# A change to a kernel

A Trainium2 kernel in Tile for eight cores. Each change is traced through the code before it is run; then its result is given, and at the end why.

## The inputs

From the reference program:

~~~python
kernel_name = 'mk_perceiver_d1_seqx_r2_476550'
~~~

The reference program's inputs, by name, type and shape, before any split over the cores:

~~~text
x: bfloat16 [1, 512, 512]
ctx_1024: bfloat16 [1, 8192, 512]
L0_xattn_in_proj_weight: bfloat16 [1536, 512]
L0_xattn_in_proj_bias: bfloat16 [1536]
L0_xattn_out_proj_weight: bfloat16 [512, 512]
L0_xattn_out_proj_bias: bfloat16 [512]
L0_attn_in_proj_weight: bfloat16 [1536, 512]
L0_attn_in_proj_bias: bfloat16 [1536]
L0_attn_out_proj_weight: bfloat16 [512, 512]
L0_attn_out_proj_bias: bfloat16 [512]
L0_ffn_W_gate: bfloat16 [512, 8]
L0_ffn_W_in: bfloat16 [8, 512, 2048]
L0_ffn_b_in: bfloat16 [8, 2048]
L0_ffn_W_out: bfloat16 [8, 2048, 512]
L0_ffn_b_out: bfloat16 [8, 512]
~~~

## The kernel

This version passes the check below. Parts that the changes do not touch are left out, as marked.

~~~python
from concourse import mybir
import concourse.bass as bass
F32 = mybir.dt.float32
BF = mybir.dt.bfloat16
I32 = mybir.dt.int32
U32 = mybir.dt.uint32
AF = mybir.ActivationFunctionType
OP = mybir.AluOpType
AX = mybir.AxisListType
ET = mybir.EngineType
PSUM = bass.MemoryType.PSUM
GROUPS = [list(range(8))]
SCALE = 1.0 / float(32.0 ** 0.5)
EPS = 1e-5
BIG = 4096.0
def input_shard_spec():
    return {}
def kernel(tc, ins, outs):
    nc = tc.nc
    V, A, G, T, S = nc.vector, nc.scalar, nc.gpsimd, nc.tensor, nc.sync
    xw = ins["L0_xattn_in_proj_weight"]
    xbias = ins["L0_xattn_in_proj_bias"]
    ctx = ins["ctx_1024"][0]
    x_in = ins["x"][0]
    with (
        tc.tile_pool(name="cst", bufs=1) as cst,
        tc.tile_pool(name="wk", bufs=2) as wk,
        tc.tile_pool(name="ps", bufs=1, space=PSUM) as ps,
    ):
        def psS():
            return ps.tile([128, 3, 512], F32, tag="S", name="S", bufs=2)
        def psM():
            return ps.tile([128, 512], F32, tag="M", name="M", bufs=1)
        def psMb():
            return ps.tile([128, 8, 128], BF, tag="M", name="Mb", bufs=1)
        def psA():
            return ps.tile([128, 512], F32, tag="acc", name="acc", bufs=1)
        iotaJ = cst.tile([128, 128], F32, name="iotaJ")
        G.iota(iotaJ[:], [[1, 128]], base=0, channel_multiplier=0, allow_small_or_imprecise_dtypes=True)
        iotaP = cst.tile([128, 1], F32, name="iotaP")
        G.iota(iotaP[:], [[0, 1]], base=0, channel_multiplier=1, allow_small_or_imprecise_dtypes=True)
        mhalf = cst.tile([128, 1], F32, name="mhalf")
        G.memset(mhalf[:], -0.5)
        onesb = cst.tile([128, 128], BF, name="onesb")
        V.memset(onesb[:], 1.0)
        Vaug = cst.tile([128, 8, 16, 33], BF, name="Vaug")
        G.memset(Vaug[:, :, :, 32:33], 1.0)
        payA = cst.tile([128, 3, 528], BF, name="payA")
        pay3 = cst.tile([128, 532], BF, name="pay3")
        G.memset(pay3[:, 528:532], 0.0)
        xs = cst.tile([128, 4, 512], BF, name="xs")
        WkT = cst.tile([128, 4, 512], BF, name="WkT")
        WqT = cst.tile([128, 4, 512], BF, name="WqT")
        WvT = cst.tile([128, 4, 512], BF, name="WvT")
        cT = cst.tile([128, 4, 1024], BF, name="cT")
        bqk = cst.tile([128, 2, 4], BF, name="bqk")
        bv_bc = cst.tile([128, 512], BF, name="bv_bc")
        with tc.manual_schedule(engines={ET.SP, ET.Activation}):
            S.dma_start_transpose(WkT[:, :, 0:128], xw[512:640, :])
            A.dma_start(out=xs[:, 0], in_=x_in[0:128, :])
            S.dma_start_transpose(WqT[:, :, 0:128], xw[0:128, :])
            A.dma_start(out=xs[:, 1], in_=x_in[128:256, :])
            pid_s = S.partition_id()
            S.dma_start_transpose(cT[:, :, 0:512], ctx[bass.ds(pid_s * 1024, 512), :])
            A.dma_start(out=bqk[:], in_=xbias[0:1024].rearrange("(s c p) -> p s c", p=128, s=2), allow_slow_non_contiguous=True)
            S.dma_start_transpose(cT[:, :, 512:1024], ctx[bass.ds(pid_s * 1024 + 512, 512), :])
            A.dma_start(out=xs[:, 2:4], in_=x_in[256:512, :].rearrange("(t p) e -> p t e", p=128))
            A.dma_start(out=bv_bc[:], in_=xbias[1024:1536].unsqueeze(0).to_broadcast([128, 512]))
            dmy = cst.tile([1, 1], F32, name="dmy")
            A.activation(dmy[:], onesb[0:1, 0:1], AF.Exp)
            S.dma_start_transpose(WvT[:], xw[1024:1536, :])
            S.dma_start_transpose(WkT[:, :, 128:512], xw[640:1024, :])
            S.dma_start_transpose(WqT[:, :, 128:512], xw[128:512, :])
            Wo2Tr = cst.tile([128, 4, 64], BF, name="Wo2Tr")
            S.dma_start_transpose(Wo2Tr[:], ins["L0_attn_out_proj_weight"][bass.ds(pid_s * 64, 64), :])
            xT = wk.tile([128, 4, 512], BF, name="xT", tag="bigB", bufs=1)
            S.dma_start_transpose(xT[:], x_in[:, :])
            WoT = cst.tile([128, 4, 512], BF, name="WoT")
            S.dma_start_transpose(WoT[:], ins["L0_xattn_out_proj_weight"][:, :])
            xs48 = cst.tile([48, 512], BF, name="xs48")
            for t in range(3):
                S.dma_start(out=xs48[16 * t:16 * t + 16, :], in_=x_in[bass.ds(pid_s * 16 + 128 * t, 16), :])
            Wv2 = cst.tile([128, 4, 512], BF, name="Wv2")
            aw = ins["L0_attn_in_proj_weight"].rearrange("(c j t d) e -> t j d c e", t=3, d=32, j=4)[2]
            ab = ins["L0_attn_in_proj_bias"].rearrange("(c j t d) -> t j d c", t=3, d=32, j=4)[2]
            bv2 = cst.tile([128, 4], BF, name="bv2")
            for j in range(4):
                S.dma_start(out=Wv2[32 * j:32 * j + 32, :], in_=aw[j])
            bo_col = cst.tile([128, 4], BF, name="bo_col")
            S.dma_start(out=bo_col[:], in_=ins["L0_xattn_out_proj_bias"].rearrange("(c p) -> p c", p=128), allow_slow_non_contiguous=True)
            Won = wk.tile([128, 4, 512], BF, name="Won", tag="bigA", bufs=1)
# ... lines 92 to 94 left out
            Wo2n = wk.tile([128, 4, 512], BF, name="Wo2n", bufs=1)
            S.dma_start(out=Wo2n[:], in_=ins["L0_attn_out_proj_weight"].rearrange("(c p) v -> p c v", p=128))
            bo2_col = cst.tile([128, 4], BF, name="bo2_col")
            S.dma_start(out=bo2_col[:], in_=ins["L0_attn_out_proj_bias"].rearrange("(c p) -> p c", p=128), allow_slow_non_contiguous=True)
            bo2r = cst.tile([1, 64], BF, name="bo2r")
            S.dma_start(out=bo2r[:], in_=ins["L0_attn_out_proj_bias"][bass.ds(pid_s * 64, 64)].unsqueeze(0))
            bo_row = cst.tile([1, 512], BF, name="bo_row")
            S.dma_start(out=bo_row[:], in_=ins["L0_xattn_out_proj_bias"][:].unsqueeze(0))
            Wg = cst.tile([128, 4, 8], BF, name="Wg")
            S.dma_start(out=Wg[:], in_=ins["L0_ffn_W_gate"].rearrange("(c p) e -> p c e", p=128))
            rowb = cst.tile([1, 512], BF, name="rowb")
            S.dma_start(out=rowb[:], in_=ins["L0_ffn_b_out"][bass.ds(pid_s, 1), :])
            b_in = cst.tile([1, 2048], BF, name="b_in")
            S.dma_start(out=b_in[:], in_=ins["L0_ffn_b_in"][bass.ds(pid_s, 1), :])
            Win = cst.tile([128, 4, 2048], BF, name="Win")
            S.dma_start(out=Win[:], in_=ins["L0_ffn_W_in"][bass.ds(pid_s, 1)].rearrange("o (c p) m -> p (o c) m", p=128))
            Wout = cst.tile([128, 16, 512], BF, name="Wout")
            S.dma_start(out=Wout[:], in_=ins["L0_ffn_W_out"][bass.ds(pid_s, 1)].rearrange("o (m p) d -> p (o m) d", p=128))
        pid_v = V.partition_id()
        def rsqrt(var, n):
            v = wk.tile([128, n], F32, name="rs_v", tag=f"rs_v{n}")
            V.tensor_scalar(v[:], var, EPS, None, OP.add)
            yi = wk.tile([128, n], I32, name="rs_i", tag=f"rs_i{n}")
            V.tensor_scalar(yi[:], v[:].bitcast(I32), -0.5, float(0x5F3759DF), OP.mult, OP.add)
            y = yi[:].bitcast(F32)
            for _ in range(2):
                t = wk.tile([128, n], F32, name="rs_t", tag=f"rs_t{n}")
                if n == 1:
                    V.scalar_tensor_tensor(t[:], y, v[:], y, OP.mult, OP.mult)
                else:
                    V.tensor_tensor(t[:], y, y, OP.mult)
                    V.tensor_tensor(t[:], t[:], v[:], OP.mult)
                V.tensor_scalar(t[:], t[:], -0.5, 1.5, OP.mult, OP.add)
                y2 = wk.tile([128, n], F32, name="rs_y", tag=f"rs_y{n}", bufs=3)
                V.tensor_tensor(y2[:], y, t[:], OP.mult)
                y = y2[:]
            return y
        def layernorm(dst, src, pool=False):
            st = wk.tile([128, 6], F32, name="bn_s", bufs=4)
            V.bn_stats(st[:], src)
            mv = wk.tile([128, 2], F32, name="bn_m", bufs=4)
            V.bn_aggr(mv[:], st[:])
            if pool:
                ve = wk.tile([128, 1], F32, name="bn_e", bufs=4)
                V.tensor_scalar(ve[:], mv[:, 1:2], EPS, None, OP.add)
                rt = wk.tile([128, 1], F32, name="bn_r", bufs=4)
                G.tensor_tensor(rt[:], ve[:], mhalf[:], OP.pow)
# ... lines 142 to 145 left out
        def transpose4(src, name, eng=None):
            pt = psMb()
            for c in range(4):
                T.transpose(pt[:, c], src[:, c * 128:(c + 1) * 128], ident[:])
            dst = wk.tile([128, 4, 128], BF, name=name)
            V.tensor_copy(dst[:], pt[:, 0:4])
            return dst
        xnT = cst.tile([128, 4, 512], BF, name="xnT")
        KT = cst.tile([128, 4, 1024], BF, name="KT")
        QT = cst.tile([128, 4, 512], BF, name="QT")
        xn = {}
        def ln_x(t):
            xn[t] = wk.tile([128, 512], BF, name="xn", bufs=4)
            layernorm(xn[t][:], xs[:, t], pool=True)
        def tr_x(t):
            pt = psMb()
            for c in range(4):
                T.transpose(pt[:, c], xn[t][:, c * 128:(c + 1) * 128], ident[:])
            V.tensor_copy(xnT[:, :, t * 128:(t + 1) * 128], pt[:, 0:4])
        def k_proj(g, n):
            m = psM()
            for c in range(4):
                T.matmul(m[:], lhsT=WkT[:, c, g * 128:(g + 1) * 128], rhs=cT[:, c, n * 512:(n + 1) * 512], start=(c == 0), stop=(c == 3))
                if c < 3:
                    yield
            V.tensor_scalar(KT[:, g, n * 512:(n + 1) * 512], m[:], bqf[:, 1, g:g + 1], None, OP.add)
        def q_proj(g, q0, q1):
            m = psM()
            n = (q1 - q0) * 128
            for c in range(4):
                T.matmul(m[:, 0:n], lhsT=WqT[:, c, g * 128:(g + 1) * 128], rhs=xnT[:, c, q0 * 128:q1 * 128], start=(c == 0), stop=(c == 3))
                if c < 3:
                    yield
            V.tensor_scalar(QT[:, g, q0 * 128:q1 * 128], m[:, 0:n], bqf[:, 0, g:g + 1], None, OP.add)
        last_pro = [None]
        def after(ins, prev, why):
            tc.add_manual_dep(ins.ins, prev.ins.name, mybir.DependencyInfo(mybir.DependencyClass.NoSync, mybir.DependencyReason.DATA), reason=why)
        def v_proj(g, n):
            m = psM()
            for k in range(4):
                kt = n * 4 + k
                for c in range(4):
                    mm = T.matmul(m[:, k * 128:(k + 1) * 128], lhsT=cT[:, c, kt * 128:(kt + 1) * 128], rhs=WvT[:, c, g * 128:(g + 1) * 128], start=(c == 0), stop=(c == 3))
                if k < 3:
                    yield
            V.tensor_tensor(Vaug[:, n * 4:n * 4 + 4, 4 * g:4 * g + 4, 0:32], m[:].rearrange("p (k h d) -> p k h d", d=32, h=4),
                            bv_bc[:, g * 128:(g + 1) * 128].rearrange("p (h d) -> p h d", d=32).unsqueeze(1).to_broadcast([128, 4, 4, 32]), OP.add)
        NA = 3
        banksA = [(g, kt, j) for g in range(4) for kt in range(8) for j in range(4)]
        banksB = [(g, hf, j) for g in range(4) for hf in range(2) for j in range(4)]
        units = [(0, banksA[i:i + 3]) for i in range(0, 128, 3)] + [(1, banksB[i:i + 3]) for i in range(0, 32, 3)]
        nA = 43
        accs = [None]
        def emit_qk(u):
            s = psS()
            ph, bk = units[u]
            n = len(bk)
            p = wk.tile([128, 3, 512], BF, name="P", bufs=4)
            if ph == 0:
                for b, (g, kt, j) in enumerate(bk):
                    T.matmul(s[:, b, 0:384], lhsT=KT[32 * j:32 * j + 32, g, kt * 128:(kt + 1) * 128], rhs=QT[32 * j:32 * j + 32, g, 0:384], start=True, stop=True)
                A.activation(p[:, 0:n, 0:384], s[:, 0:n, 0:384], AF.Exp, scale=SCALE)
            else:
                for kt in range(4):
                    for b, (g, hf, j) in enumerate(bk):
                        k0 = (hf * 4 + kt) * 128
                        T.matmul(s[:, b, kt * 128:(kt + 1) * 128], lhsT=KT[32 * j:32 * j + 32, g, k0:k0 + 128],
                                 rhs=QT[32 * j:32 * j + 32, g, 384:512], start=True, stop=True)
                A.activation(p[:, 0:n], s[:, 0:n], AF.Exp, scale=SCALE)
            return p
        def emit_av(p, b, ph, bank):
            g, k, j = bank
            if k == 0 and j == 0:
                accs[0] = psA()
            ac = accs[0]
            if ph == 0:
                for qb in range(3):
                    T.matmul(ac[:, (qb * 4 + j) * 33:(qb * 4 + j + 1) * 33], lhsT=p[:, b, qb * 128:(qb + 1) * 128], rhs=Vaug[:, k, 4 * g + j, :],
                             start=(k == 0 and j == 0 and qb == 0), stop=(k == 7 and j == 3 and qb == 2), skip_group_check=True)
                if k == 7 and j == 3:
                    av = ac[:, 0:396].rearrange("p (q h d) -> p q h d", d=33, h=4)
                    V.tensor_copy(payA[:, :, g * 128:(g + 1) * 128].rearrange("p q (h d) -> p q h d", d=32), av[:, :, :, 0:32])
                    V.tensor_copy(payA[:, :, 512 + 4 * g:516 + 4 * g], av[:, :, :, 32])
                    if g == 3:
                        reduce_own()
                    return True
                return False
            for kt in range(4):
                T.matmul(ac[:, j * 33:(j + 1) * 33], lhsT=p[:, b, kt * 128:(kt + 1) * 128], rhs=Vaug[:, k * 4 + kt, 4 * g + j, :],
                         start=(k == 0 and j == 0 and kt == 0), stop=(k == 1 and j == 3 and kt == 3), skip_group_check=True)
            if k == 1 and j == 3:
                av = ac[:, 0:132].rearrange("p (h d) -> p h d", d=33)
                ev = (lambda o, i: A.copy(o, i)) if g == 3 else (lambda o, i: V.tensor_copy(o, i))
                ev(pay3[:, g * 128:(g + 1) * 128].rearrange("p (h d) -> p h d", d=32), av[:, :, 0:32])
                ev(pay3[:, 512 + 4 * g:516 + 4 * g], av[:, :, 32])
                return True
            return False
        parts = {}
        def exchange(out, src, **pat):
            read = [src] if "reduce" in pat else []
            with tc.collective(replica_groups=GROUPS, shared_outs=[out], shared_ins=read, sems=1) as cc:
                (r,) = cc.sems
                n = cc.remote_dma_broadcast_einops(out, src, remote_sem=r, **pat)
                cc.wait_inc(r, n, acquire=[out], acquire_for_writing=read)
        own8 = []
        def reduce_own():
            own8.append(cst.tile([48, 528], BF, name="own8"))
            exchange(own8[0][:], payA[:], reduce="R (S a) t f -> S (t a) f", op=OP.add)
        payW = cst.tile([128, 6, 64], BF, name="payW")
        payB = cst.tile([128, 3, 64], BF, name="payB")
        base48 = cst.tile([48, 8, 64], BF, name="base48")
        WcTr = cst.tile([128, 4, 64], BF, name="WcTr")
        allW = cst.tile([128, 8, 6, 64], BF, name="allW")
        def center_v(c):
            if True:
                st = wk.tile([128, 6], F32, name="bn_s", bufs=4)
                V.bn_stats(st[:], Wv2[:, c])
                mv = wk.tile([128, 2], F32, name="bn_m", bufs=4)
                V.bn_aggr(mv[:], st[:])
                V.tensor_scalar(Wv2[:, c], Wv2[:, c], mv[:, 0:1], None, OP.subtract)
        def w_comb():
            m = psM()
            for ec in range(4):
                for c in range(4):
                    T.matmul(m[:, ec * 64:(ec + 1) * 64], lhsT=Wv2[:, c, ec * 128:(ec + 1) * 128], rhs=Wo2Tr[:, c, :], start=(c == 0), stop=(c == 3))
            for c in range(4):
                T.matmul(m[:, 256:320], lhsT=bv2[:, c:c + 1].to_broadcast([128, 128]), rhs=Wo2Tr[:, c, :], start=(c == 0), stop=False)
            T.matmul(m[:, 256:320], lhsT=onesb[0:1, :], rhs=bo2r[:], start=False, stop=True)
            V.tensor_copy(WcTr[:], m[:, 0:256].rearrange("p (c f) -> p c f", f=64))
            V.tensor_copy(payW[:, 5], m[:, 256:320])
        def g_comb():
            m = psM()
            for hc in range(4):
# ... lines 279 to 290 left out
        GX = cst.tile([128, 4, 32], BF, name="GX")
        TH = cst.tile([128, 4, 16], BF, name="TH")
        GO = cst.tile([128, 4, 32], BF, name="GO")
        lgx = cst.tile([128, 2, 2, 8], F32, name="lgx")
        x48T = cst.tile([128, 4, 48], BF, name="x48T")
        bcw = cst.tile([128, 8], F32, name="bcw")
        def hilo(dst, both, shape, name):
            f = wk.tile(shape, F32, name=name, bufs=1)
            V.tensor_reduce(f[:], both, AX.X, OP.add)
            V.tensor_copy(dst[0], f[:])
            V.tensor_tensor(dst[1], f[:], dst[0], OP.subtract)
        def gate1():
            m = psM()
            for c in range(4):
                T.matmul(m[:, 0:8], lhsT=onesb[:], rhs=Wg[:, c, :], start=(c == 0), stop=(c == 3))
            mean = wk.tile([128, 8], F32, name="wgm", bufs=1)
            V.tensor_scalar(mean[:], m[:, 0:8], 1.0 / 512, None, OP.mult)
            f = wk.tile([128, 4, 8], F32, name="wgf", bufs=1)
            V.tensor_tensor(f[:], Wg[:], mean[:].unsqueeze(1).to_broadcast([128, 4, 8]), OP.subtract)
            V.tensor_copy(GX[:, :, 0:8], f[:])
            V.tensor_tensor(GX[:, :, 8:16], f[:], GX[:, :, 0:8], OP.subtract)
        def gate2():
            m = psM()
            for vc in range(4):
                for c in range(4):
                    T.matmul(m[:, vc * 16:(vc + 1) * 16], lhsT=Wo2n[:, c, vc * 128:(vc + 1) * 128], rhs=GX[:, c, 0:16], start=(c == 0), stop=(c == 3))
            hilo((TH[:, :, 0:8], TH[:, :, 8:16]), m[:, 0:64].rearrange("p (v i e) -> p v e i", e=8, i=2), [128, 4, 8], "thf")
        def gate3():
            m = psM()
            for ec in range(4):
                for c in range(4):
                    T.matmul(m[:, ec * 16:(ec + 1) * 16], lhsT=Wv2[:, c, ec * 128:(ec + 1) * 128], rhs=TH[:, c, :], start=(c == 0), stop=(c == 3))
            for c in range(4):
                T.matmul(m[:, 64:80], lhsT=bv2[:, c:c + 1].to_broadcast([128, 128]), rhs=TH[:, c, :], start=(c == 0), stop=False)
            for c in range(4):
                T.matmul(m[:, 64:80], lhsT=bo2_col[:, c:c + 1].to_broadcast([128, 128]), rhs=GX[:, c, 0:16], start=False, stop=(c == 3))
            hilo((GX[:, :, 16:24], GX[:, :, 24:32]), m[:, 0:64].rearrange("p (v i e) -> p v e i", e=8, i=2), [128, 4, 8], "gxf")
            V.tensor_reduce(bcw[:], m[:, 64:80].rearrange("p (i e) -> p e i", i=2), AX.X, OP.add)
        def gate4():
            m = psM()
            for hc in range(4):
                for c in range(4):
                    T.matmul(m[:, hc * 32:(hc + 1) * 32], lhsT=Won[:, c, hc * 128:(hc + 1) * 128], rhs=GX[:, c, :], start=(c == 0), stop=(c == 3))
            for t in range(2):
# ... lines 335 to 337 left out
                for c in range(4):
                    T.matmul(m[0:n, 128 + t * 32:128 + (t + 1) * 32], lhsT=bo_col[:, c:c + 1].to_broadcast([128, n]), rhs=GX[:, c, :], start=False, stop=(c == 3))
            gd = GO[:].rearrange("p h (k i e) -> p (h k) i e", k=2, i=2)
            hilo((gd[:, :, 0, :], gd[:, :, 1, :]), m[:, 0:128].rearrange("p (h i e) -> p h e i", i=2, e=8), [128, 8, 8], "gof")
            for t in range(2):
                n = 48 if t == 0 else 128
                V.tensor_reduce(lgx[0:n, t], m[0:n, 128 + t * 32:160 + t * 32].rearrange("p (k i e) -> p k e i", k=2, i=2), AX.X, OP.add)
                V.tensor_tensor(lgx[0:n, t, 0, :], lgx[0:n, t, 0, :], bcw[0:n], OP.add)
        def x48_tr():
            pt = psMb()
            for c in range(4):
                T.transpose(pt[:, c, 0:48], xs48[:, c * 128:(c + 1) * 128], ident[0:48, 0:48])
            V.tensor_copy(x48T[:], pt[:, 0:4, 0:48])
        payX = cst.tile([48, 780], F32, name="payX")
        allX = cst.tile([128, 3, 780], F32, name="allX")
        x2_3 = cst.tile([128, 512], F32, name="x2_3")
        x2n_3 = cst.tile([128, 512], BF, name="x2n_3")
        mask_3 = cst.tile([128, 8], BF, name="mask_3")
        comb_3 = cst.tile([128, 8], F32, name="comb_3")
# ... lines 357 to 360 left out
        posm = cst.tile([128, 4, 8], F32, name="posm")
        sel = cst.tile([128, 4, 128], BF, name="sel")
        def rs(var):
            n = var.shape[0]
            ve = wk.tile([n, 1], F32, name=f"bn_e{n}", bufs=4)
            V.tensor_scalar(ve[:], var, EPS, None, OP.add)
            rt = wk.tile([n, 1], F32, name=f"bn_r{n}", bufs=4)
            G.tensor_tensor(rt[:], ve[:], mhalf[0:n], OP.pow)
            return rt[:]
        def stats(src):
            n = src.shape[0]
            st = wk.tile([n, 6], F32, name=f"bn_s{n}", bufs=4)
            V.bn_stats(st[:], src)
            mv = wk.tile([n, 2], F32, name=f"bn_m{n}", bufs=4)
            V.bn_aggr(mv[:], st[:])
            return mv
        def x1_mm(xps, n, oT, res):
            T.matmul(xps, lhsT=onesb[0:1, 0:n], rhs=bo_row[:], start=True, stop=False)
            T.matmul(xps, lhsT=ident[0:n, 0:n], rhs=res, start=False, stop=False)
            for c in range(4):
                T.matmul(xps, lhsT=oT[:, c, :], rhs=WoT[:, c, :], start=False, stop=(c == 3))
        def u_mm(m, n, oT, base):
            T.matmul(m, lhsT=ident[0:n, 0:n], rhs=base, start=True, stop=False)
            for c in range(4):
                T.matmul(m, lhsT=oT[:, c, :], rhs=allW[:, :, c, :], start=False, stop=(c == 3))
        def g_mm(g, n, oT):
            for c in range(4):
                T.matmul(g[0:n, 0:32], lhsT=oT[:, c, :], rhs=GO[:, c, :], start=(c == 0), stop=(c == 3))
        def mk_x1b(x1b, xps, n):
            V.tensor_tensor(x1b.rearrange("p (r f) -> p r f", f=64), xps.rearrange("p (r f) -> p r f", f=64), allW[0:n, :, 5, :], OP.add)
        def logits(g, n, lx, r1, mdst):
            ab = wk.tile([n, 2, 8], F32, name=f"ab{n}", bufs=1)
            V.tensor_reduce(ab[:], g[0:n, 0:32].rearrange("p (k i e) -> p k e i", k=2, i=2), AX.X, OP.add)
            V.tensor_tensor(ab[:], ab[:], lx, OP.add)
            lg = wk.tile([n, 8], F32, name=f"lg{n}", bufs=1)
            V.scalar_tensor_tensor(lg[:], ab[:, 1, :], r1, ab[:, 0, :], OP.mult, OP.add)
            mx = wk.tile([n, 8], F32, name=f"mx{n}", bufs=1)
            V.max(mx[:], lg[:])
            V.tensor_scalar(mdst, lg[:], mx[:, 1:2], None, OP.is_ge)
            return lg, mx
        def weights(lg, mx, r2, msk, cdst, n):
            sm = wk.tile([n, 1], F32, name=f"sm{n}", bufs=1)
            V.tensor_tensor(sm[:], mx[:, 0:1], mx[:, 1:2], OP.add)
            ar = wk.tile([n, 8], F32, name=f"ar{n}", bufs=1)
            V.tensor_scalar(ar[:], lg[:], 2.0, sm[:], OP.mult, OP.subtract)
            V.tensor_scalar(ar[:], ar[:], r2, 0.5, OP.mult, OP.mult)
            th = wk.tile([n, 8], F32, name=f"th{n}", bufs=1)
            A.activation(th[:], ar[:], AF.Tanh)
            V.tensor_scalar(th[:], th[:], 0.5, 0.5, OP.mult, OP.add)
            V.tensor_tensor(cdst, th[:], msk, OP.mult)
        def positions(qbs):
            p = psA()
            off = wk.tile([128, len(qbs), 8], F32, name=f"off{len(qbs)}", bufs=1)
            for i, qb in enumerate(qbs):
                second = qb % 2 == 1
                T.matmul(p[:, i * 8:i * 8 + 8], lhsT=tri[:], rhs=mask[qb], start=True, stop=not second)
                if second:
                    T.matmul(p[:, i * 8:i * 8 + 8], lhsT=onesb[:], rhs=mask[qb - 1], start=False, stop=True)
                V.tensor_scalar(off[:, i], mask[qb], -BIG, BIG, OP.mult, OP.add)
            V.tensor_tensor(posm[:, qbs[0]:qbs[0] + len(qbs)], p[:, 0:8 * len(qbs)].rearrange("p (i e) -> p i e", e=8), off[:], OP.add)
            for qb in qbs:
                V.tensor_scalar(sel[:, qb], iotaJ[:], posm[:, qb, bass.ds(pid_v, 1)], None, OP.is_equal)
        def chain_own():
            ov = own8[0]
            rl = wk.tile([48, 16], F32, name="rl48", bufs=1)
            V.reciprocal(rl[:], ov[:, 512:528])
            on = wk.tile([48, 512], BF, name="on", bufs=1)
            V.tensor_tensor(on[:].rearrange("p (h d) -> p h d", d=32), ov[:, 0:512].rearrange("p (h d) -> p h d", d=32), rl[:].unsqueeze(2).to_broadcast([48, 16, 32]), OP.mult)
            yield 1
            pt = psMb()
            for c in range(4):
                T.transpose(pt[:, c, 0:48], on[:, c * 128:(c + 1) * 128], ident[0:48, 0:48])
            oT = wk.tile([128, 4, 48], BF, name="oT48", bufs=1)
            V.tensor_copy(oT[:], pt[:, 0:4, 0:48])
            yield 1
            m = psM()
            xps = m[0:48, :]
            x1_mm(xps, 48, oT, xs48[:])
            yield 1
            mv = stats(xps)
            r1 = rs(mv[:, 1:2])
            x1b = wk.tile([48, 512], F32, name="x1b48", tag="x1b", bufs=1)
            mk_x1b(x1b[:], xps, 48)
            yield 1
            m = psM()
            u_mm(m[0:48, :], 48, oT, base48[:])
            yield 1
            x2o = payX[:, 0:512]
            V.scalar_tensor_tensor(x2o, m[0:48, :], r1, x1b[:], OP.mult, OP.add)
            g = psM()
            g_mm(g, 48, oT)
            mo = payX[:, 768:772].bitcast(BF)
            lg, mx = logits(g, 48, lgx[0:48, 0], r1, mo)
            mv2 = stats(x2o)
            r2 = rs(mv2[:, 1:2])
            yield 99
            V.tensor_scalar(payX[:, 512:768].bitcast(BF), x2o, mv2[:, 0:1], r2, OP.subtract, OP.mult)
            weights(lg, mx, r2, mo, payX[:, 772:780], 48)
        def chain3():
            qb = 3
            pt = parts[qb]
            ls = wk.tile([128, 16], F32, name="ls", bufs=1)
            V.tensor_reduce(ls[:], pt[:, :, 512:528].rearrange("p r h -> p h r"), AX.X, OP.add)
            rl = wk.tile([128, 16], F32, name="rl", bufs=1)
            V.reciprocal(rl[:], ls[:])
            rh = wk.tile([128, 512], BF, name="rh", bufs=1)
            V.tensor_copy(rh[:].rearrange("p (h d) -> p h d", d=32), rl[:].unsqueeze(2).to_broadcast([128, 16, 32]))
            big = psS()
            lps, sps, xps = big[:, 0], big[:, 1], big[:, 2]
            for c in range(4):
                for r in range(8):
                    T.matmul(sps[:, c * 128:(c + 1) * 128], lhsT=pt[:, r, c * 128:(c + 1) * 128], rhs=ident[:], start=(r == 0), stop=(r == 7))
                if c == 1:
                    for cc in range(4):
                        T.matmul(lps[:, cc * 128:(cc + 1) * 128], lhsT=rh[:, cc * 128:(cc + 1) * 128], rhs=ident[:], start=True, stop=True)
            lb = wk.tile([128, 512], F32, name="lb", tag="lb", bufs=1)
            A.copy(lb[:], lps)
            oT = wk.tile([128, 4, 128], BF, name="oT", bufs=1)
# ... lines 479 to 488 left out
            x1b = wk.tile([128, 512], F32, name="x1b", tag="x1b", bufs=1)
# ... lines 490 to 501 left out
        def moe(sb):
# ... lines 503 to 514 left out
            xg = wk.tile([128, 4, 128], BF, name="xg")
# ... lines 516 to 521 left out
            h = wk.tile([128, 16, 128], BF, name="h", tag="bigB", bufs=1)
            third = {}
            def win(g):
                if g == 2:
                    third[0] = psM()
                o = third[0][:] if g == 2 else big[:, g % 3]
                for k in range(4):
                    mt = g * 4 + k
                    if g >= 2:
                        T.matmul(o[:, k * 128:(k + 1) * 128], lhsT=b_in[0:1, mt * 128:(mt + 1) * 128], rhs=onesb[0:1, :], start=(k == 0), stop=False, skip_group_check=True)
                    for c in range(4):
                        T.matmul(o[:, k * 128:(k + 1) * 128], lhsT=Win[:, c, mt * 128:(mt + 1) * 128], rhs=xg[:, c, :], start=False, stop=(c == 3), skip_group_check=True)
                A.activation(h[:, g * 4:g * 4 + 4].rearrange("p k j -> p (k j)"), o, AF.Gelu)
            def wout(g):
                for k in range(4):
                    mt = g * 4 + k
                    T.matmul(big[:, 2], lhsT=h[:, mt, :], rhs=Wout[:, mt, :], start=False, stop=(mt == 15))
# ... lines 539 to 548 left out
            wout(1)
            yield "o1"
            wout(2)
            wout(3)
            yp = wk.tile([128, 512], BF, name="yp")
# ... lines 554 to 556 left out
        def moe_send(sb):
            every = wk.tile([128, 8, 512], BF, name="yall", tag="parts", bufs=3)
            exchange(every[:], yps[sb][:], repeat="R p f -> S p R f")
            yall[sb] = every
        selT = {}
        def sel_sw(qb):
            sw = wk.tile([128, 8, 128], BF, name="sw", bufs=3)
            for e in range(8):
                V.tensor_scalar(sw[:, e], iotaJ[:], posm[:, qb, e:e + 1], comb[qb][:, e:e + 1], OP.is_equal, OP.mult)
            return sw
        def sel_tr(qb, sw, pt):
            for e in range(8):
                T.transpose(pt[:, e], sw[:, e], ident[:])
            st = wk.tile([128, 8, 128], BF, name="st", tag="P", bufs=4)
            A.copy(st[:, 0:4], pt[:, 0:4])
            V.tensor_copy(st[:, 4:8], pt[:, 4:8])
            selT[qb] = st
        def final(qb, m):
            for e in range(8):
                T.matmul(m, lhsT=selT[qb][:, e, :], rhs=yall[qb // 2][:, e, :], start=(e == 0), stop=(e == 7))
            r = wk.tile([128, 512], BF, name="res")
            V.tensor_tensor(r[:], m, x2[qb], OP.add)
            S.dma_start(out=outs[0][0][qb * 128:(qb + 1) * 128, :], in_=r[:])
        nu = len(units)
        bg = []
        def once(*fns):
            for f in fns:
                f()
            yield from ()
        def whole(gen):
            for _ in gen:
                pass
            yield from ()
        bg.append((0, whole(v_proj(0, 0))))
        bg.append((1, v_proj(0, 1)))
        bg.append((3, once(lambda: tr_x(3))))
        bg.append((4, q_proj(0, 3, 4)))
        for g in (1, 2, 3):
            bg += [(5, k_proj(g, 0)), (5, q_proj(g, 0, 4)), (5, v_proj(g, 0)), (5, k_proj(g, 1)), (5, v_proj(g, 1))]
        bg.append((20, once(x48_tr)))
        bg.append((30, once(w_comb)))
        bg.append((30, once(gate1)))
        bg.append((30, once(g_comb)))
        bg.append((30, once(gate2)))
        bg.append((45, once(gate3)))
        bg.append((46, once(gate4)))
        warm = [None]
        def keep_warm(m, n):
            for _ in range(n):
                T.matmul(m, lhsT=onesb[:], rhs=WkT[:, 0, 0:m.shape[1]], start=False, stop=True, skip_group_check=True)
        chains = [[48, 0, chain_own(), False]]
        def step_chain(c, u):
            try:
                r = next(c[2])
                c[0] = u + r
            except StopIteration:
                c[2] = None
        bqf = cst.tile([128, 2, 4], F32, name="bqf")
        bo_f = cst.tile([128, 4], F32, name="bo_f")
        ident = cst.tile([128, 128], BF, name="ident")
        tri = cst.tile([128, 128], BF, name="tri")
        with tc.manual_schedule(engines={ET.PE, ET.DVE, ET.Activation, ET.Pool}):
            if True:
                V.tensor_scalar(ident[:], iotaJ[:], iotaP[:], None, OP.is_equal)
                V.tensor_scalar(tri[:], iotaJ[:], iotaP[:], None, OP.is_gt)
                wrm = psA()
                for i in range(40):
                    T.matmul(wrm[:, 0:128], lhsT=onesb[:], rhs=onesb[:], start=True, stop=True)
                rr = []
                for t in range(4):
                    xn[t] = wk.tile([128, 512], BF, name="xn", bufs=4)
                def ln_stats(t):
                    st = wk.tile([128, 6], F32, name="bn_s", bufs=4)
                    V.bn_stats(st[:], xs[:, t])
                    mv = wk.tile([128, 2], F32, name="bn_m", bufs=4)
                    V.bn_aggr(mv[:], st[:])
                    ve = wk.tile([128, 1], F32, name="bn_e", bufs=4)
                    V.tensor_scalar(ve[:], mv[:, 1:2], EPS, None, OP.add)
                    rt = wk.tile([128, 1], F32, name="bn_r", bufs=4)
                    G.tensor_tensor(rt[:], ve[:], mhalf[:], OP.pow)
                    rr.append((mv, rt))
                def ln_app(t):
                    V.tensor_scalar(xn[t][:], xs[:, t], rr[t][0][:, 0:1], rr[t][1][:], OP.subtract, OP.mult)
                ln_stats(0)
                ln_stats(1)
                V.tensor_copy(bqf[:], bqk[:])
                ln_stats(2)
                ln_app(0)
# ... lines 645 to 647 left out
                for t in range(3):
                    if t == 2:
                        pt2 = s0[:, 2].bitcast(BF).rearrange("p (c q) -> p c q", q=128)
                    else:
                        pt = ps.tile([128, 8, 128], BF, tag="M" if t == 0 else "acc", name="Mb", bufs=1)
                        pt2 = pt[:]
                    for c in range(4):
                        T.transpose(pt2[:, c], xn[t][:, c * 128:(c + 1) * 128], ident[:])
                    V.tensor_copy(xnT[:, :, t * 128:(t + 1) * 128], pt2[:, 0:4])
                for c in range(4):
                    T.matmul(s0[:, 0, 0:384], lhsT=WqT[:, c, 0:128], rhs=xnT[:, c, 0:384], start=(c == 0), stop=(c == 3))
                V.tensor_scalar(QT[:, 0, 0:384], s0[:, 0, 0:384], bqf[:, 0, 0:1], None, OP.add)
                ln_stats(3)
                for n in range(2):
                    for c in range(4):
                        last_pro[0] = T.matmul(s0[:, 1 + n], lhsT=WkT[:, c, 0:128], rhs=cT[:, c, n * 512:(n + 1) * 512], start=(c == 0), stop=(c == 3))
                    if n == 0:
                        A.activation(KT[:, 0, 0:256], s0[:, 1, 0:256], AF.Identity, bias=bqf[:, 1, 0:1])
                        V.tensor_scalar(KT[:, 0, 256:512], s0[:, 1, 256:512], bqf[:, 1, 0:1], None, OP.add)
                        ptile0 = emit_qk(0)
                        ln_app(3)
                    else:
                        V.tensor_scalar(KT[:, 0, 512:1024], s0[:, 2], bqf[:, 1, 0:1], None, OP.add)
            if True:
                ptile = {0: ptile0}
                for u in range(nu + 2):
                    if 0 < u < nu:
                        ptile[u] = emit_qk(u)
                    rest = []
                    if u >= 2:
                        ph, bk = units[u - 2]
                        todo = list(enumerate(bk))
                        while todo:
                            b, bank = todo.pop(0)
                            if emit_av(ptile[u - 2], b, ph, bank):
                                break
                        rest = todo
                    left = 2
                    did = 0
                    while left and bg and bg[0][0] <= u:
                        try:
                            next(bg[0][1])
                            left -= 1
                            did += 1
                        except StopIteration:
                            bg.pop(0)
                            did += 1
                            left = 0
                    if not bg and chains[0][2] is not None and u >= chains[0][0]:
                        step_chain(chains[0], u)
                    for b, bank in rest:
                        emit_av(ptile[u - 2], b, ph, bank)
                    if u >= 2 and did < 2 and u < nu:
                        keep_warm(accs[0][:, 400:512], 6)
                    if u in (22, 24, 26, 28):
                        center_v((u - 22) // 2)
            every3 = wk.tile([128, 8, 532], BF, name="parts", tag="parts", bufs=3)
            parts[3] = every3
            with tc.collective(replica_groups=GROUPS, shared_outs=[every3[:], allX[:]], sems=2) as cc:
                r3, rx = cc.sems
                n3 = cc.remote_dma_broadcast_einops(every3[:], pay3[:], remote_sem=r3, repeat="R p f -> S p R f")
                while chains[0][2] is not None:
                    step_chain(chains[0], 0)
                nx = cc.remote_dma_broadcast_einops(allX[:], payX[:], remote_sem=rx, repeat="R (t a) f -> S (R a) t f", sizes={"t": 3})
                cc.wait_inc(r3, n3, acquire=[every3[:]])
                cc.wait_inc(rx, nx, acquire=[allX[:]])
            m0, m1, c3 = moe(0), moe(1), chain3()
            def go(gen, n=1):
                for _ in range(n):
                    next(gen, None)
            A.activation(dmy[:], onesb[0:1, 0:1], AF.Gelu)
            go(m0)
            idle = psM()
            T.matmul(idle[:], lhsT=onesb[:], rhs=WkT[:, 0, :], start=True, stop=True)
            keep_warm(idle[:], 9)
            go(c3, 2)
            positions([0, 1, 2])
# ... lines 725 to 736 left out
            pt = ps.tile([128, 8, 128], BF, tag="acc", name="Mb", bufs=1)
# ... lines 738 to 740 left out
            pt = ps.tile([128, 8, 128], BF, tag="acc", name="Mb", bufs=1)
            sel_tr(1, sw1, pt)
            go(m1)
            pt = ps.tile([128, 8, 128], BF, tag="acc", name="Mb", bufs=1)
# ... lines 745 to 747 left out
            pt = ps.tile([128, 8, 128], BF, tag="acc", name="Mb", bufs=1)
# ... lines 749 to 757 left out
~~~

## The check

Each version is built for the chip and then run in the instruction-level simulator with its race detector on. The run must end, and the outputs must be finite and agree with the reference within bounds. A version can fail by a data race, a semaphore race, a deadlock, NaN or inf, wrong values, a read of memory that it has not written, or a refusal by the build. The simulator fills memory that was never written with NaN and refuses most reads of bytes that still belong to an earlier tile. Tile gives a tile its slot at its first write; tiles of one tag take their slots in the order in which the code first writes them, while other ready work may be reordered; a deadlock over slots is found when the kernel is built.

## Change 1, to the kernel above

~~~diff
--- before.py
+++ after.py
@@ -29,9 +29,12 @@
     ):
         def psS():
             return ps.tile([128, 3, 512], F32, tag="S", name="S", bufs=2)
+        halves = [None, 0]
         def psM():
+            halves[0] = None
             return ps.tile([128, 512], F32, tag="M", name="M", bufs=1)
         def psMb():
+            halves[0] = None
             return ps.tile([128, 8, 128], BF, tag="M", name="Mb", bufs=1)
         def psA():
             return ps.tile([128, 512], F32, tag="acc", name="acc", bufs=1)
@@ -162,39 +165,36 @@
             for c in range(4):
                 T.transpose(pt[:, c], xn[t][:, c * 128:(c + 1) * 128], ident[:])
             V.tensor_copy(xnT[:, :, t * 128:(t + 1) * 128], pt[:, 0:4])
+        def half():
+            if halves[0] is None:
+                m = psM()
+                halves[0] = m
+            halves[1] ^= 1
+            return halves[0][:, halves[1] * 256:halves[1] * 256 + 256]
         def k_proj(g, n):
-            m = psM()
-            for c in range(4):
-                T.matmul(m[:], lhsT=WkT[:, c, g * 128:(g + 1) * 128], rhs=cT[:, c, n * 512:(n + 1) * 512], start=(c == 0), stop=(c == 3))
-                if c < 3:
-                    yield
-            V.tensor_scalar(KT[:, g, n * 512:(n + 1) * 512], m[:], bqf[:, 1, g:g + 1], None, OP.add)
+            m = half()
+            for c in range(4):
+                T.matmul(m, lhsT=WkT[:, c, g * 128:(g + 1) * 128], rhs=cT[:, c, n * 256:(n + 1) * 256], start=(c == 0), stop=(c == 3))
+            V.tensor_scalar(KT[:, g, n * 256:(n + 1) * 256], m, bqf[:, 1, g:g + 1], None, OP.add)
         def q_proj(g, q0, q1):
-            m = psM()
             n = (q1 - q0) * 128
-            for c in range(4):
-                T.matmul(m[:, 0:n], lhsT=WqT[:, c, g * 128:(g + 1) * 128], rhs=xnT[:, c, q0 * 128:q1 * 128], start=(c == 0), stop=(c == 3))
-                if c < 3:
-                    yield
-            V.tensor_scalar(QT[:, g, q0 * 128:q1 * 128], m[:, 0:n], bqf[:, 0, g:g + 1], None, OP.add)
+            m = half()[:, 0:n]
+            for c in range(4):
+                T.matmul(m, lhsT=WqT[:, c, g * 128:(g + 1) * 128], rhs=xnT[:, c, q0 * 128:q1 * 128], start=(c == 0), stop=(c == 3))
+            V.tensor_scalar(QT[:, g, q0 * 128:q1 * 128], m, bqf[:, 0, g:g + 1], None, OP.add)
         last_pro = [None]
         def after(ins, prev, why):
             tc.add_manual_dep(ins.ins, prev.ins.name, mybir.DependencyInfo(mybir.DependencyClass.NoSync, mybir.DependencyReason.DATA), reason=why)
         def v_proj(g, n):
-            m = psM()
-            for k in range(4):
-                kt = n * 4 + k
-                for c in range(4):
-                    mm = T.matmul(m[:, k * 128:(k + 1) * 128], lhsT=cT[:, c, kt * 128:(kt + 1) * 128], rhs=WvT[:, c, g * 128:(g + 1) * 128], start=(c == 0), stop=(c == 3))
-                if k < 3:
-                    yield
-            V.tensor_tensor(Vaug[:, n * 4:n * 4 + 4, 4 * g:4 * g + 4, 0:32], m[:].rearrange("p (k h d) -> p k h d", d=32, h=4),
-                            bv_bc[:, g * 128:(g + 1) * 128].rearrange("p (h d) -> p h d", d=32).unsqueeze(1).to_broadcast([128, 4, 4, 32]), OP.add)
-        NA = 3
-        banksA = [(g, kt, j) for g in range(4) for kt in range(8) for j in range(4)]
+            m = half()
+            for k in range(2):
+                kt = n * 2 + k
+                for c in range(4):
+                    T.matmul(m[:, k * 128:(k + 1) * 128], lhsT=cT[:, c, kt * 128:(kt + 1) * 128], rhs=WvT[:, c, g * 128:(g + 1) * 128], start=(c == 0), stop=(c == 3))
+            V.tensor_tensor(Vaug[:, n * 2:n * 2 + 2, 4 * g:4 * g + 4, 0:32], m.rearrange("p (k h d) -> p k h d", d=32, h=4),
+                            bv_bc[:, g * 128:(g + 1) * 128].rearrange("p (h d) -> p h d", d=32).unsqueeze(1).to_broadcast([128, 2, 4, 32]), OP.add)
         banksB = [(g, hf, j) for g in range(4) for hf in range(2) for j in range(4)]
-        units = [(0, banksA[i:i + 3]) for i in range(0, 128, 3)] + [(1, banksB[i:i + 3]) for i in range(0, 32, 3)]
-        nA = 43
+        units = [(0, [(g, kt, j) for j in range(4)]) for g in range(4) for kt in range(8)] + [(1, banksB[i:i + 3]) for i in range(0, 32, 3)]
         accs = [None]
         def emit_qk(u):
             s = psS()
@@ -202,9 +202,12 @@
             n = len(bk)
             p = wk.tile([128, 3, 512], BF, name="P", bufs=4)
             if ph == 0:
-                for b, (g, kt, j) in enumerate(bk):
-                    T.matmul(s[:, b, 0:384], lhsT=KT[32 * j:32 * j + 32, g, kt * 128:(kt + 1) * 128], rhs=QT[32 * j:32 * j + 32, g, 0:384], start=True, stop=True)
-                A.activation(p[:, 0:n, 0:384], s[:, 0:n, 0:384], AF.Exp, scale=SCALE)
+                flat = s[:].rearrange("p a b -> p (a b)")
+                g, kt = bk[0][0:2]
+                for j, q0, q1 in ((0, 0, 3), (1, 0, 1), (2, 0, 2), (3, 0, 3), (1, 1, 3), (2, 2, 3)):
+                    T.matmul(flat[:, j * 384 + q0 * 128:j * 384 + q1 * 128], lhsT=KT[32 * j:32 * j + 32, g, kt * 128:(kt + 1) * 128],
+                             rhs=QT[32 * j:32 * j + 32, g, q0 * 128:q1 * 128], start=True, stop=True)
+                A.activation(p[:], s[:], AF.Exp, scale=SCALE)
             else:
                 for kt in range(4):
                     for b, (g, hf, j) in enumerate(bk):
@@ -219,8 +222,9 @@
                 accs[0] = psA()
             ac = accs[0]
             if ph == 0:
+                pf = p[:].rearrange("p a b -> p (a b)")
                 for qb in range(3):
-                    T.matmul(ac[:, (qb * 4 + j) * 33:(qb * 4 + j + 1) * 33], lhsT=p[:, b, qb * 128:(qb + 1) * 128], rhs=Vaug[:, k, 4 * g + j, :],
+                    T.matmul(ac[:, (qb * 4 + j) * 33:(qb * 4 + j + 1) * 33], lhsT=pf[:, j * 384 + qb * 128:j * 384 + (qb + 1) * 128], rhs=Vaug[:, k, 4 * g + j, :],
                              start=(k == 0 and j == 0 and qb == 0), stop=(k == 7 and j == 3 and qb == 2), skip_group_check=True)
                 if k == 7 and j == 3:
                     av = ac[:, 0:396].rearrange("p (q h d) -> p q h d", d=33, h=4)
@@ -374,10 +378,11 @@
             mv = wk.tile([n, 2], F32, name=f"bn_m{n}", bufs=4)
             V.bn_aggr(mv[:], st[:])
             return mv
-        def x1_mm(xps, n, oT, res):
-            T.matmul(xps, lhsT=onesb[0:1, 0:n], rhs=bo_row[:], start=True, stop=False)
-            T.matmul(xps, lhsT=ident[0:n, 0:n], rhs=res, start=False, stop=False)
-            for c in range(4):
+        def x1_mm(xps, n, oT, res, part=None):
+            if part != 1:
+                T.matmul(xps, lhsT=onesb[0:1, 0:n], rhs=bo_row[:], start=True, stop=False)
+                T.matmul(xps, lhsT=ident[0:n, 0:n], rhs=res, start=False, stop=False)
+            for c in {0: (0,), 1: (1, 2, 3), None: range(4)}[part]:
                 T.matmul(xps, lhsT=oT[:, c, :], rhs=WoT[:, c, :], start=False, stop=(c == 3))
         def u_mm(m, n, oT, base):
             T.matmul(m, lhsT=ident[0:n, 0:n], rhs=base, start=True, stop=False)
@@ -435,7 +440,9 @@
             yield 1
             m = psM()
             xps = m[0:48, :]
-            x1_mm(xps, 48, oT, xs48[:])
+            x1_mm(xps, 48, oT, xs48[:], 0)
+            yield 1
+            x1_mm(xps, 48, oT, xs48[:], 1)
             yield 1
             mv = stats(xps)
             r1 = rs(mv[:, 1:2])
@@ -583,28 +590,31 @@
             for f in fns:
                 f()
             yield from ()
-        def whole(gen):
-            for _ in gen:
-                pass
-            yield from ()
-        bg.append((0, whole(v_proj(0, 0))))
-        bg.append((1, v_proj(0, 1)))
-        bg.append((3, once(lambda: tr_x(3))))
-        bg.append((4, q_proj(0, 3, 4)))
+        def bg_add(step, fn, *args):
+            bg.append((step, once(lambda: fn(*args))))
+        bg_add(0, v_proj, 0, 0)
+        bg_add(0, v_proj, 0, 1)
+        bg_add(2, v_proj, 0, 2)
+        bg_add(3, v_proj, 0, 3)
+        bg_add(4, tr_x, 3)
+        bg_add(5, q_proj, 0, 3, 4)
         for g in (1, 2, 3):
-            bg += [(5, k_proj(g, 0)), (5, q_proj(g, 0, 4)), (5, v_proj(g, 0)), (5, k_proj(g, 1)), (5, v_proj(g, 1))]
-        bg.append((20, once(x48_tr)))
-        bg.append((30, once(w_comb)))
-        bg.append((30, once(gate1)))
-        bg.append((30, once(g_comb)))
-        bg.append((30, once(gate2)))
-        bg.append((45, once(gate3)))
-        bg.append((46, once(gate4)))
+            t = 8 * g
+            order = [(k_proj, g, 0), (q_proj, g, 0, 2), (q_proj, g, 2, 4), (v_proj, g, 0), (k_proj, g, 1), (v_proj, g, 1), (k_proj, g, 2), (v_proj, g, 2), (k_proj, g, 3), (v_proj, g, 3)]
+            for i, o in enumerate(order):
+                bg_add(t - 4 + (i * 8) // 10, *o)
+        bg_add(27, x48_tr)
+        bg_add(28, w_comb)
+        bg_add(29, gate1)
+        bg_add(30, g_comb)
+        bg_add(31, gate2)
+        bg_add(32, gate3)
+        bg_add(33, gate4)
         warm = [None]
         def keep_warm(m, n):
             for _ in range(n):
                 T.matmul(m, lhsT=onesb[:], rhs=WkT[:, 0, 0:m.shape[1]], start=False, stop=True, skip_group_check=True)
-        chains = [[48, 0, chain_own(), False]]
+        chains = [[37, 0, chain_own(), False]]
         def step_chain(c, u):
             try:
                 r = next(c[2])
@@ -682,25 +692,22 @@
                             if emit_av(ptile[u - 2], b, ph, bank):
                                 break
                         rest = todo
-                    left = 2
                     did = 0
-                    while left and bg and bg[0][0] <= u:
-                        try:
-                            next(bg[0][1])
-                            left -= 1
-                            did += 1
-                        except StopIteration:
-                            bg.pop(0)
-                            did += 1
-                            left = 0
+                    while bg and bg[0][0] <= u:
+                        for _ in bg.pop(0)[1]:
+                            pass
+                        did += 1
+                    if not bg:
+                        halves[0] = None
                     if not bg and chains[0][2] is not None and u >= chains[0][0]:
                         step_chain(chains[0], u)
+                        did += 1
                     for b, bank in rest:
                         emit_av(ptile[u - 2], b, ph, bank)
-                    if u >= 2 and did < 2 and u < nu:
-                        keep_warm(accs[0][:, 400:512], 6)
-                    if u in (22, 24, 26, 28):
-                        center_v((u - 22) // 2)
+                    if u >= 2 and did == 0 and u < nu:
+                        keep_warm(accs[0][:, 400:512], 8)
+                    if u in (18, 20, 22, 24):
+                        center_v((u - 18) // 2)
             every3 = wk.tile([128, 8, 532], BF, name="parts", tag="parts", bufs=3)
             parts[3] = every3
             with tc.collective(replica_groups=GROUPS, shared_outs=[every3[:], allX[:]], sems=2) as cc:
~~~

### Trace

1. The hunks, in order.
- `halves = [None, 0]`: `psM` and `psMb` now reset `halves[0]`. Tag "M", one bank.
- `half()`: hands out 256-column halves of one "M" tile. `k_proj`, `q_proj` and `v_proj` use it, with 256-wide `n`, and no longer yield.
- `units`: phase 0 becomes 32 units of four heads. `NA`, `nA` and `banksA` go.
- `emit_qk`, phase 0: six matmuls into a flat view of the three "S" banks, then one Exp over all of `s`.
- `emit_av`: reads `p` through a flat view.
- `x1_mm` and `chain_own`: x1 is split over two steps.
- Background list: new step numbers; the chain starts at 37.
- Main loop: drains every due item, changes `keep_warm`, and moves `center_v` to 18, 20, 22 and 24.

2. Half tiles: can the second half's `start=True` damage the first? Each function finishes its accumulation group before it returns. The next `start` clears bits over the bank, not data, so a finished half keeps its sums. VectorE may still be reading half 0 when PE writes half 1 of the same bank. Both views belong to one tile, and Tile orders a same-bank pair of two engines within a tensor. That closes it.

3. Lifetime of the half tile: is a handle used after a later "M" tile has been written? `tr_x` calls `psMb`, which clears the handle. The gates and `w_comb` call `psM`, and `if not bg: halves[0] = None` ends the use. The prologue's direct `ps.tile(... tag="M" ...)` comes before any `half()`. A stale handle is therefore never written.

4. K coverage against reads. Group g has t = 8g, and `(i * 8) // 10` for i = 0..9 gives 0,0,1,2,3,4,4,5,6,7. So k0 is at t-4, k1 at t-1, k2 at t and k3 at t+2. Unit u = 8g+kt reads K block kt at u: kt 2 at t+2, kt 4 at t+4 and kt 6 at t+6. Each is later than its writer. For g = 1 the head item `q_proj 0,3,4` has step 5, so k0 runs at 5, still before 8.

5. V coverage. v0 is at t-2, v1 at t, v2 at t+1 and v3 at t+3. The AV for kt is emitted at t+kt+2, so kt 6 is read at t+8. For g = 0, v0 and v1 come at u = 0, v2 at 2 and v3 at 3, against reads at 2, 4, 6 and 8. Q blocks: `q_proj(1,2,4)` follows `tr_x(3)` in the list. Every operand is written first.

6. Flat scores: does a matmul cross a bank? Banks are columns 0-511, 512-1023 and 1024-1535.
- j0 0-2: columns 0-383, bank 0.
- j1 0: columns 384-511, bank 0.
- j2 0-1: columns 768-1023, bank 1.
- j3 0-2: columns 1152-1535, bank 2.
- j1 1-2: columns 512-767, bank 1.
- j2 2: columns 1024-1151, bank 2.

All 1536 columns are written once and none crosses. Exp fills all of `p`, and AV's `j * 384 + qb * 128` matches. No unwritten score is read.

7. May those six matmuls share banks? `lhsT=KT[32 * j:32 * j + 32, ...]` and the matching `rhs` start at partition 32j, so each head is a different K=32 row tile. The first is row tile 0 into bank 0 for 384 columns; immediately after comes row tile 1 into bank 0 for 128 columns. The Trainium skill (TensorE, packing small matmuls) says matmuls on distinct row groups run concurrently, starting about 4 ns apart. At 384 columns the first streams for at least 160 ns, so the second overlaps it.

8. Is that overlap harmless because the columns are disjoint? The skill's PSUM page says different row tiles cannot access the same bank at the same time, that software must synchronise them, and that two such writes in one bank × quadrant raise PSUM_COLLISION at four or more fp32 columns. The outputs cover all 128 partitions, so every quadrant is shared. Disjoint columns do not help.

9. Does anything order the two? Tile gives two TensorE instructions queue order only, which is not enough across row tiles. All six write the same `s` tile with no wait between them, and `manual_schedule` keeps their order as written. More pairs follow: j2 then j1 in bank 1, and j3 then j2 in bank 2. The removed loop wrote `s[:, b, 0:384]` with one j per b, so its three row tiles went to three separate banks. Phase 1 still does so: `b` selects the bank, and bank b's next write comes from the same row tile. The change removes that separation in all 32 phase-0 units, first at `emit_qk(0)`.

10. Accumulator: `psA()` is taken at k = 0, j = 0, and g ends at j = 3 of its last unit, so `rest` is empty in phase 0. `keep_warm` writes columns 400-511, outside the 396 used. Its `start=False` cannot clear the AV bits.

11. Order of weights and exchange. `center_v` runs at 18 to 24, before `w_comb` at 28. `g_comb` is at 30, its body partly left out. `reduce_own` is emitted when unit 31 is consumed at u = 33. The background list empties at 33. The chain starts at 37, after `own8` exists. nu = 32 + 11 = 43, so the loop runs to 44; the remaining chain steps run inside the collective, as the `while` shows.

12. Split x1: part 0 issues the bias, the residual and c = 0; part 1 issues c = 1..3 with `stop` at 3. Between them only "acc" and "S" are written, because `bg` is empty. The open group in "M" is undisturbed.

13. Weighing: halves, schedule, V and K coverage, and the chain all close. What remains is the pair of unsynchronised row-tile writes into bank 0, present on every phase-0 unit from the first. The printed lines put no wait there, so the forecast is a PSUM bank conflict. The residual doubt is whether the simulator's detector treats two TensorE writes as a conflict; if it does not, the values come out right.

Verdict before the run: it fails with a data race (chance of passing: 42 in 100).

### Result

The version failed with a data race.

~~~text
concourse.bass_interp.WorkerRaceCondition: Worker process crashed during simulation: 1 (exit code 1), 2 (exit code 1), 3 (exit code 1), 4 (exit code 1), 5 (exit code 1), 6 (exit code 1), 7 (exit code 1), 8 (exit code 1)
Worker 1 raised bass_rust.PsumBankConflict: PSUM bank conflict (core 0): PE WRITE(S_326) and the earlier PE WRITE(S_326) both use PSUM bank 4, partitions 0-31, and nothing orders them: the earlier instruction is PE instruction #122 and engine PE is only synchronized with PE instructions through #120. PSUM collision: two Tensor Engine matmuls from different row tiles (stationary operands at SBUF partitions 0 and 32, tiling mode 32x128) write the same PSUM bank quadrant (partitions 0-127 and 0-127) without ordering. The PE array runs different row tiles of one tiling mode concurrently; on trn2 t [cut]
Prior Instruction I-328 :  PE Matmult out=[dt.float32@S_326_set:[[1536, 128], [1, 384]]] in=[dt.bfloat16@QT_188_set:[[2048, 32], [1, 384]], dt.bfloat16@KT_187_set:[[4096, 32], [1, 128]]] start_tensor_calc=True stop_tensor_calc=True tile_size=(32, 128) tile_position=(0, 0) ldweights=False  layer=timed_kernel
Current Instruction I-329 :  PE Matmult out=[dt.float32@S_326_set+384:[[1536, 128], [1, 128]]] in=[dt.bfloat16@QT_188_set+65536:[[2048, 32], [1, 128]], dt.bfloat16@KT_187_set+131072:[[4096, 32], [1, 128]]] start_tensor_calc=True stop_tensor_calc=True tile_size=(32, 128) tile_position=(32, 0) ldweights=False  layer=timed_kernel
Prior Instruction Traceback:
File "kernel.py", line 677, in kernel
ptile0 = emit_qk(0)
File "kernel.py", line 208, in emit_qk
T.matmul(flat[:, j * 384 + q0 * 128:j * 384 + q1 * 128], lhsT=KT[32 * j:32 * j + 32, g, kt * 128:(kt + 1) * 128],
~~~

## Trying a fix

Steps 7 to 9 found it: prior I-328 is head 0, row tile (0, 0), 384 columns; current I-329 is head 1, tile (32, 0), column 384, in PSUM bank 4. PE knows PE only through #120, not #122. The later bank pairs need the same ordering. The message is cut.

~~~diff
--- before.py
+++ after.py
@@ -205,5 +205,8 @@
                 flat = s[:].rearrange("p a b -> p (a b)")
                 g, kt = bk[0][0:2]
-                for j, q0, q1 in ((0, 0, 3), (1, 0, 1), (2, 0, 2), (3, 0, 3), (1, 1, 3), (2, 2, 3)):
+                for j, q0, q1 in ((0, 0, 3), (2, 0, 2), (3, 0, 3), (1, 0, 1), (1, 1, 3), (2, 2, 3)):
+                    if (j, q0) == (1, 0):
+                        gap = wk.tile([128, 3, 1], F32, name="gap", bufs=2)
+                        V.tensor_copy(gap[:], s[:, :, 256:257])
                     T.matmul(flat[:, j * 384 + q0 * 128:j * 384 + q1 * 128], lhsT=KT[32 * j:32 * j + 32, g, kt * 128:(kt + 1) * 128],
                              rhs=QT[32 * j:32 * j + 32, g, q0 * 128:q1 * 128], start=True, stop=True)
~~~

Heads 0, 2 and 3 fill separate banks first. The VectorE copy reads flat columns 256, 768 and 1280, so it waits for all three; Tile's same-bank ordering then makes the second trio wait for the copy. That trio also uses separate banks. Four heads and one Exp stay. The copy adds 32 bytes per partition per buffer (12 of data, padded by Tile). The main risks are bank tracking across disjoint columns and a second fault in the halves or the left-out lines. Chance of passing: 82 in 100.

The patched version passed the check.

The run confirms that the patch cures the reported conflict, with four heads and one Exp per unit kept; it was not run on a chip. The single three-bank copy gives up overlap between the two trios, and makes TensorE wait for VectorE's earlier work in all 32 phase-0 units. The new order and the copy were only tested together. Phase 1 needs no mending: each bank `b` keeps one head per unit.

## Why change 1 failed

The deciding rule is on the Trainium skill's PSUM page: different row tiles may not write one bank × quadrant at the same time, and software must order them. Before the change the phase-0 loop protected these lines by giving each bank `b` one head, hence one row tile per unit. A chip would be harmed: the skill page measured error 1004 for such writes at four or more fp32 columns per matmul.

The trace in hindsight. The forecast was right, by the right cause. Steps 7 to 9 decided it, and they hold. Recounting the column ranges, the list steps for K and V, nu = 32 + 11 = 43 and the 160 ns gives the same numbers. The result settles step 13's doubt: the detector does treat two TensorE writes from different row tiles as a conflict. The failing run stopped before the later pairs in banks 1 and 2; they are faults by the same rule, and the patched version orders them too. Step 11 rested in part on `g_comb`, whose body is partly left out; the pass of the patched version shows no second fault there.

To carry over. When a change repacks matmul outputs across PSUM banks, list for each bank the start partitions of the stationary operands that write it; writes from two different row tiles of one tiling mode into one bank × quadrant need an ordering that queue order and disjoint columns do not give.
